# Graph filter convolution, normalisation and second graph layer over 64 graphs

A Trainium2 kernel in raw Bass, and a series of changes to it. Each change is traced through the code, then its result is given.

The kernel treats 64 graphs as 32 pairs, and every engine runs its own `step` function in which stages A, B1, B2, C1, N1, C2 and N2 work on pairs t, t-1, t-2, t-3, t-4, t-4 and t-5. On the compute engines `steps` writes out steps 0 to 5 and 30 to 36 with an integer `t` and runs steps 6 to 29 in a `Fori` of six steps per trip. Some buffers have three or six slots chosen by the pair number, while others, such as `Z`, `L2`, `S2` and the PSUM tensors `H` and `M`, are reused for every pair. Semaphores that rise once per pair order the engines, so a wait for a count such as `t + 1` stands for one pair's instruction having finished. A second, slower branch recomputes all pairs when `general` is positive.

## The inputs

The reference program's inputs, by name, type and shape:

~~~text
x: float32 [64, 128, 128]
adj: float32 [64, 128, 128]
L0_gnn_widths: float32 [20]
L0_gnn_offsets: float32 [20]
L0_gnn_w_in2f: float32 [128, 128]
L0_gnn_fw1: float32 [20, 128]
L0_gnn_fb1: float32 [128]
L0_gnn_fw2: float32 [128, 128]
L0_gnn_fb2: float32 [128]
L0_gnn_ow1: float32 [128, 128]
L0_gnn_ob1: float32 [128]
L0_gnn_ow2: float32 [128, 128]
L0_gnn_ob2: float32 [128]
L1_gnn_W: float32 [128, 128]
L1_gnn_b: float32 [128]
~~~

## The kernel

This version passes the check below. Parts that the changes do not touch are left out, as marked.

~~~python
import math
from contextlib import ExitStack
import concourse.bass as bass
from concourse import mybir
F32 = mybir.dt.float32
BF16 = mybir.dt.bfloat16
U32 = mybir.dt.uint32
I32 = mybir.dt.int32
ALU = mybir.AluOpType
ACT = mybir.ActivationFunctionType
AX = mybir.AxisListType
B, N, C, R = 64, 128, 128, 20
PAIRS = B // 2
G = 2
TAB = 34
MAIN = 5
SLOTS = G * (MAIN + 1)
GROUPS, PER = SLOTS // 4, 4
RING = 3
UNROLL = 2 * RING
FIRST = 2 * C + 4 + R
PACKED = FIRST + 4 * C
CUTOFF = 5.0
LN2 = math.log(2.0)
CLAMP = 40.0
EPS = 1e-5
MAGIC = 1.5 * 2.0 ** 23
COS = [(-1.0) ** k * (math.pi / 10) ** (2 * k) / math.factorial(2 * k) for k in range(7)]
GRAPH_OF = [0, 0, 0, 0, 0, 0, 1, 1, 1, 1, 1, 1]
def build(nc, x, xT, adj, adjT, weights, biases, out):
    ctx = ExitStack()
    with ctx:
        def sb(name, shape, dt=F32):
            return ctx.enter_context(nc.sbuf_tensor(name, shape, dt))
        def pb(name, shape):
            return ctx.enter_context(nc.psum_tensor(name, shape, F32))
        def sem(name):
            return ctx.enter_context(nc.semaphore(name))
# ... lines 39 to 67 left out
        ADJ = sb("ADJ", [N, UNROLL, G * N])
        XT = sb("XT", [C, RING, G * N])
        KEY = sb("KEY", [N, G, N])
        KEY2 = sb("KEY2", [N, G, N])
        IDX = sb("IDX", [N, G, 16], U32)
        over = sb("over", [N, G, 16 - MAIN])
        cnt = sb("cnt", [N, RING, G], BF16)
        end = sb("end", [N, G])
        SEL = sb("SEL", [N, G, N])
        SELa = sb("SELa", [N, G, N])
        rel = sb("rel", [N, G])
        mask = sb("mask", [N, G, 16])
        picked = sb("picked", [N, G, 2, 16])
        SV = sb("SV", [N, RING, 2, SLOTS])
        RC = sb("RC", [N, RING, SLOTS])
        VB = sb("VB", [N, SLOTS, 32])
        usq = sb("usq", [N, SLOTS])
        acc = sb("acc", [N, SLOTS])
        live = sb("live", [N, SLOTS])
        YT = sb("YT", [N, RING, 2 * G, C + TAB])
        M0 = sb("M0", [N, RING, G * N])
        YW0 = sb("YW0", [N, RING, G, C])
        SQ = sb("SQ", [N, GROUPS * N])
        FT = sb("FT", [N, RING, GROUPS * N])
        negs = sb("negs", [N, G * N])
        news = sb("news", [N, 8])
        flags = sb("flags", [N, 8])
        E = sb("E", [C, PER, GROUPS * N])
        S = sb("S", [C, RING, PER, GROUPS * N])
        P = sb("P", [N, GROUPS, PER * C])
        OH = sb("OH", [N, SLOTS, N])
        AGG = sb("AGG", [C, G * N])
        X = sb("X", [N, RING, G * C])
        XB = sb("XB", [N, RING, G * C])
        HM = sb("HM", [C, G * N])
        L2 = sb("L2", [C, G * N])
        S2 = sb("S2", [C, G * N])
        Z = sb("Z", [N, G * C])
        st = sb("st", [N, 2, G, 6])
# ... lines 107 to 111 left out
        ADN = sb("ADN", [N, RING, G * N])
# ... lines 113 to 116 left out
        U = sb("U", [N, G * C])
        V = sb("V", [N, G * C])
        Z2 = sb("Z2", [N, G * C])
        OUT = sb("OUT", [N, RING, G * C])
# ... lines 121 to 130 left out
        H = pb("H", [N, PER, 512])
        Wb = [pb(f"Wb{k}", [N, PER * C]) for k in range(2)]
        AG = pb("AG", [N, 512])
        M = pb("M", [N, 512])
        HH = H[:, :, 0:GROUPS * N]
        T1, T2, T3, T4 = (H[:, k, 0:G * N].rearrange("p (g c) -> p g c", g=G) for k in range(4))
        RANK = M[:, 504:506]
        GO = M[:, 0:G * (C + TAB)].rearrange("p (g c) -> p g c", g=G)
        def pair(t):
            return t.rearrange("p (g c) -> p g c", g=G)
        w_dma = sem("w_dma")
# ... lines 142 to 150 left out
        pe_c2 = sem("pe_c2")
        v_setup = sem("v_setup")
        loadA = [sem(f"loadA{r}") for r in range(UNROLL)]
        loadX = [sem(f"loadX{r}") for r in range(RING)]
        loadD = [sem(f"loadD{r}") for r in range(RING)]
        stored = [sem(f"stored{r}") for r in range(RING)]
        names = ("key_ready top8_ready key2_ready top16_ready over_ready idx_ready cnt_ready news_ready rank_mm rank_ready sela_ready sel_ready "
                 "y_mm y_ready gather_mm yo_ready rel_ready mask_ready picked_ready slots_ready vb_ready "
                 "m0_ready yw0_ready rc_ready bcast_mm sq_ready f_ready neg_ready h_mm hb_mm e_ready s_ready "
                 "agg_mm agg_ready ow1_mm e2_ready s2_ready ow2_mm xb_ready z_ready "
                 "x1_ready a2_mm ns_ready a2_ready out_mm rn_ready u_ready v_ready z2_ready out_ready "
                 "flags_ready st_ready mv_ready rs_ready shift_ready").split()
        s = {k: sem(k) for k in names}
        w_mm = [sem(f"w_mm{g}") for g in range(GROUPS)]
        p_ready = [sem(f"p_ready{g}") for g in range(GROUPS)]
        oh_ready = [sem(f"oh_ready{g}") for g in range(GROUPS)]
        scat_mm = [sem(f"scat_mm{g}") for g in range(GROUPS)]
        oh_pool = [sem(f"oh_pool{g}") for g in range(GROUPS)]
        own = sem("own")
        flag_v = sem("flag_v")
        flag_pe = sem("flag_pe")
        flag_ready = sem("flag_ready")
        g_load = sem("g_load")
        g_stored = sem("g_stored")
        g_pair_done = sem("g_pair_done")
        gnames = ("rc y_mm y_ready pick bcast f h_mm hm l s w_mm p scat add agg "
                  "ow1_mm hm_ready l2_ready s2_ready ow2_mm z_ready xb_ready "
                  "x1_ready a2_mm ns_ready a2_ready out_mm rn_ready u_ready v_ready out_ready mv_ready rs_ready shift_ready").split()
        gs = {k: sem("g_" + k) for k in gnames}
        def wait(eng, which, value):
            if not isinstance(value, int) or value > 0:
                eng.wait_ge(which, value)
        block = ctx.enter_context(nc.Block())
        LAG = {"A": 0, "B1": 1, "B2": 2, "C1": 3, "N1": 4, "C2": 4, "N2": 5}
        AHEAD = 2
        def steps(eng, step, lag=LAG["N2"]):
            first = lag + 1
            rolls = (PAIRS - first) // UNROLL
            for t in range(first):
                step(t, t // UNROLL, t % UNROLL)
            with eng.Fori(0, rolls) as q:
                for k in range(UNROLL):
                    c = first + k
                    step(q * UNROLL + c, q + c // UNROLL, c % UNROLL)
            for t in range(first + UNROLL * rolls, PAIRS + lag):
                step(t, t // UNROLL, t % UNROLL)
        def on(t, stage):
            return not isinstance(t, int) or 0 <= t - LAG[stage] < PAIRS
        def w_bank(r, g):
            return (GROUPS * r + g) % 2
        def slot(r, lag=0):
            return (r - lag) % RING
        def turn(cyc, r, lag, ring=RING):
            return cyc * (UNROLL // ring) + (r - lag) // ring, (r - lag) % ring
        def load_a(sp, n, r):
            wait(sp, s["y_mm"], n - 2)
            sp.dma_start(XT[:, slot(r), :], xT[n]).then_inc(loadA[r], 16)
            wait(sp, s["key_ready"], n - 5)
            wait(sp, s["m0_ready"], n - 5)
            wait(sp, s["neg_ready"], n - 5)
            wait(sp, s["a2_mm"], n - 5)
            sp.dma_start(ADJ[:, r, :], adjT[n]).then_inc(loadA[r], 16)
        def load_x(sp, n, r):
            wait(sp, s["xb_ready"], n - 2)
            sp.dma_start(X[:, r, :], x[n]).then_inc(loadX[r], 16)
        def load_d(sp, n, r):
            wait(sp, s["ns_ready"], n - 2)
            sp.dma_start(ADN[:, r, :], adj[n]).then_inc(loadD[r], 16)
        @block.sync
        def _(sp):
# ... lines 221 to 225 left out
            def step(t, cyc, r):
                def has(lag):
                    return not isinstance(t, int) or 0 <= t - lag < PAIRS
                if has(0) and not (isinstance(t, int) and t == 0):
                    load_a(sp, t, r)
                if has(LAG["B2"]):
                    load_x(sp, t - LAG["B2"], slot(r, LAG["B2"]))
                if has(LAG["C2"]):
                    load_d(sp, t - LAG["C2"], slot(r, LAG["C2"]))
                lag = LAG["N2"] + AHEAD
                if has(lag):
                    rr = turn(cyc, r, lag)[1]
                    wait(sp, s["out_ready"], t - lag + 1)
                    sp.dma_start(out[t - lag], OUT[:, rr, :]).then_inc(stored[rr], 16)
            steps(sp, step, LAG["N2"] + AHEAD)
            for r in range(RING):
                sp.wait_ge(stored[r], 16 * ((PAIRS - r + RING - 1) // RING))
            sp.wait_ge(flag_ready, 1)
            general = sp.value_load(flag_i[0:1, 0:1], min_val=0, max_val=1)
            with sp.If(general > 0):
                with sp.Fori(0, PAIRS) as n:
                    sp.dma_start(ADJ[:, 0, :], adjT[n]).then_inc(g_load, 16)
                    sp.dma_start(ADN[:, 0, :], adj[n]).then_inc(g_load, 16)
                    sp.dma_start(XT[:, 0, :], xT[n]).then_inc(g_load, 16)
                    sp.dma_start(X[:, 0, :], x[n]).then_inc(g_load, 16)
                    sp.wait_ge(gs["out_ready"], n + 1)
                    sp.dma_start(out[n], OUT[:, 0, :]).then_inc(g_stored, 16)
                    sp.wait_ge(g_stored, n * 16 + 16)
                    sp.sem_inc(g_pair_done, 1)
                sp.nop()
        POOL_HOT = range(7, 12)
        def one_hot(eng, q, idx, w):
            return eng.tensor_scalar(OH[:, q, :], iota[:], idx, w, ALU.is_equal, ALU.mult)
        @block.gpsimd
        def _(pool):
            nc.gpsimd.iota(iota_i[:], pattern=[[1, N]], base=0, channel_multiplier=0).then_inc(pool_consts, 1)
            nc.gpsimd.iota(part_i[:], pattern=[[1, 1]], base=0, channel_multiplier=1).then_inc(pool_consts, 1)
            pool.wait_ge(c_dma, 32)
            def step(t, cyc, r):
                if on(t, "B2"):
                    wait(pool, scat_mm[1], t - 2)
                    wait(pool, scat_mm[2], t - 2)
                    c, rr = turn(cyc, r, 2)
                    wait(pool, loadX[rr], c * 16 + 16)
                    wait(pool, s["z_ready"], t - 4)
                    nc.gpsimd.tensor_tensor(pair(XB[:, rr, :]), pair(X[:, rr, :]),
                                            ob2_bc.unsqueeze(1).broadcast_to([N, G, C]), ALU.add).then_inc(s["xb_ready"], 1)
                    for q in POOL_HOT:
                        last = one_hot(nc.gpsimd, q, SV[:, rr, 1, q:q + 1], RC[:, rr, q:q + 1])
                        if q % PER == PER - 1:
                            last.then_inc(oh_pool[q // PER], 1)
                if on(t, "C2"):
                    rr = slot(r, 4)
                    wait(pool, s["v_ready"], t - 3)
                    wait(pool, s["out_ready"], t - 4)
                    nc.gpsimd.tensor_tensor(Z2[:], V[:], X1[:, rr, :], ALU.add).then_inc(s["z2_ready"], 1)
                if on(t, "A"):
                    wait(pool, s["slots_ready"], t + 1)
                    val = SV[:, slot(r), 0, :]
                    nc.gpsimd.tensor_tensor(usq[:], val, val, ALU.mult)
                    nc.gpsimd.tensor_scalar(live[:], val, 0.0, None, ALU.is_gt)
                    nc.gpsimd.drain()
                    nc.gpsimd.tensor_scalar(acc[:], usq[:], COS[6], COS[5], ALU.mult, ALU.add)
                    for k in range(4, -1, -1):
                        nc.gpsimd.drain()
                        nc.gpsimd.tensor_tensor(acc[:], acc[:], usq[:], ALU.mult)
                        nc.gpsimd.drain()
                        nc.gpsimd.tensor_scalar(acc[:], acc[:], 1.0, COS[k], ALU.mult, ALU.add)
                    nc.gpsimd.drain()
                    nc.gpsimd.tensor_tensor(acc[:], acc[:], acc[:], ALU.mult)
                    nc.gpsimd.drain()
                    nc.gpsimd.tensor_tensor(RC[:, slot(r), :], acc[:], live[:], ALU.mult).then_inc(s["rc_ready"], 1)
                    if isinstance(t, int) and t == 0:
                        pool.wait_ge(v_setup, 1)
                    wait(pool, s["agg_mm"], t - 2)
                    wait(pool, s["y_ready"], t + 1)
                    nc.gpsimd.tensor_tensor(YW0[:, slot(r), :, :], YT[:, slot(r), 0:2 * G:2, 0:C],
                                            W0_bc[:].unsqueeze(1).broadcast_to([N, G, C]), ALU.mult).then_inc(s["yw0_ready"], 1)
                    nc.gpsimd.drain()
            steps(pool, step)
        def act_rstd(act, q, value, k0, k1):
            act.wait_ge(q["mv_ready"], value)
            nc.scalar.activation(lnv[:, k0:k1, :], mv[:, k0:k1, :, 1], ACT.Ln, bias=EPSC)
            nc.scalar.drain()
            nc.scalar.activation(rstd[:, k0:k1, :], lnv[:, k0:k1, :], ACT.Exp, scale=-0.5).then_inc(q["rs_ready"], 1)
        def act_norm(act, q, value, k, src, dst, done):
            act.wait_ge(q["shift_ready"], value)
            for g in range(G):
                last = nc.scalar.activation(dst[:, g * C:(g + 1) * C], src[:, g * C:(g + 1) * C], ACT.Identity,
                                            bias=shift[:, k, g:g + 1], scale=rstd[:, k, g:g + 1])
            last.then_inc(done, 1)
        def act_rowsum(act, q, n, rr):
            wait(act, q["rn_ready"], n)
            for g in range(G):
                last = nc.scalar.activation(scrap[:, g * N:(g + 1) * N], ADN[:, rr, g * N:(g + 1) * N], ACT.Identity, accum_out=ns[:, g:g + 1])
            last.then_inc(q["ns_ready"], 1)
        def act_a2(act, q, n):
            act.wait_ge(q["a2_mm"], n + 1)
            nc.scalar.copy(pair(A2[:]), T3).then_inc(q["a2_ready"], 1)
        @block.scalar
        def _(act):
            nc.scalar.preload_act_table_set("natural_log_exp_and_others")
            act.wait_ge(v_c0, 1)
            def w0_gauss():
                act.wait_ge(v_c1, 1)
                nc.scalar.activation(f0[:, 0:1], noff_c, ACT.Square)
                nc.scalar.drain()
                nc.scalar.activation(f0[:, 1:2], f0[:, 0:1], ACT.Exp, scale=coef_c).then_inc(a_c1, 1)
            def w0_soft():
                act.wait_ge(v_c2, 1)
                nc.scalar.activation(s0[:, 1:2], s0[:, 0:1], ACT.Exp)
                nc.scalar.drain()
                nc.scalar.activation(s0[:, 2:3], s0[:, 1:2], ACT.Ln, bias=0.5, scale=0.5).then_inc(a_c2, 1)
            def step(t, cyc, r):
                n1, n2 = on(t, "N1"), on(t, "N2")
                if on(t, "C1"):
                    act.wait_ge(s["agg_mm"], t - 2)
                    wait(act, s["ow1_mm"], t - 3)
                    nc.scalar.copy(AGG[:], AG[:, 0:G * N]).then_inc(s["agg_ready"], 1)
                if on(t, "A") or on(t, "C1"):
                    wait(act, s["flags_ready"], t)
                if on(t, "A"):
                    c, ra = turn(cyc, r, 0, UNROLL)
                    act.wait_ge(loadA[ra], c * 32 + 32)
                    nc.scalar.activation(negs[:], ADJ[:, ra, :], ACT.Relu, scale=-1.0,
                                         accum_out=news[:, 0:1]).then_inc(s["neg_ready"], 1)
                if on(t, "C2"):
                    c, rr = turn(cyc, r, 4)
                    act.wait_ge(loadD[rr], c * 16 + 16)
                    act_rowsum(act, s, t - 4, rr)
                if on(t, "A"):
                    act.wait_ge(s["y_mm"], t + 1)
                    wait(act, p_ready[2], t - 2)
                    nc.scalar.copy(YT[:, slot(r), 0:2 * G:2, 0:C], pair(M[:, 0:G * C])).then_inc(s["y_ready"], 1)
                if isinstance(t, int) and t == 0:
                    w0_gauss()
                    w0_soft()
                if n1 or n2:
                    act_rstd(act, s, t - 3, 0 if n1 else 1, 2 if n2 else 1)
                if on(t, "B1"):
                    act.wait_ge(s["h_mm"], t)
                    nc.scalar.activation(E[:, 0:2, :], HH[:, 0:2, :], ACT.Exp, bias=FB1)
                    act.wait_ge(s["hb_mm"], t)
                    nc.scalar.activation(E[:, 2:PER, :], HH[:, 2:PER, :], ACT.Exp, bias=FB1).then_inc(s["e_ready"], 1)
                if n1:
                    act_norm(act, s, t - 3, 0, Z, X1[:, slot(r, 4), :], s["x1_ready"])
                if n2:
                    c, rr = turn(cyc, r, 5)
                    if not isinstance(t, int) or t - 5 >= RING:
                        act.wait_ge(stored[rr], c * 16)
                    act_norm(act, s, t - 3, 1, Z2, OUT[:, rr, :], s["out_ready"])
                if on(t, "C1"):
                    act.wait_ge(s["ow1_mm"], t - 2)
                    nc.scalar.activation(pair(L2[:]), T1, ACT.Exp, bias=OB1, accum_out=news[:, 5:6]).then_inc(s["e2_ready"], 1)
                    wait(act, s["ow2_mm"], t - 3)
                    act.wait_ge(s["e2_ready"], t - 2)
                    nc.scalar.activation(S2[:], L2[:], ACT.Ln, bias=0.5, scale=0.5).then_inc(s["s2_ready"], 1)
                if on(t, "A"):
                    act.wait_ge(s["gather_mm"], t + 1)
                    nc.scalar.copy(YT[:, slot(r), 1:2 * G:2, :], GO).then_inc(s["yo_ready"], 1)
                if on(t, "C2"):
                    act_a2(act, s, t - 4)
                if on(t, "B1"):
                    act.wait_ge(s["e_ready"], t)
                    nc.scalar.activation(S[:, slot(r, 1), :, :], E[:], ACT.Ln, bias=0.5, scale=0.5).then_inc(s["s_ready"], 1)
                if on(t, "A"):
                    act.wait_ge(s["slots_ready"], t + 1)
                    wait(act, s["bcast_mm"], t)
                    nc.scalar.copy(VB[:], SV[:, slot(r), 0, :].unsqueeze(2).broadcast_to([N, SLOTS, 32])).then_inc(s["vb_ready"], 1)
                    act.wait_ge(s["bcast_mm"], t + 1)
                    nc.scalar.activation(SQ[:], M[:, 0:GROUPS * N], ACT.Square, bias=noff_c).then_inc(s["sq_ready"], 1)
                    nc.scalar.drain()
                    nc.scalar.activation(FT[:, slot(r), :], SQ[:], ACT.Exp, scale=coef_c).then_inc(s["f_ready"], 1)
            steps(act, step)
            act.wait_ge(flag_ready, 1)
            general = act.value_load(flag_i[0:1, 0:1], min_val=0, max_val=1)
            with act.If(general > 0):
                with act.Fori(0, PAIRS) as n:
                    act.wait_ge(g_load, n * 64 + 64)
                    for g in range(G):
                        act.wait_ge(gs["y_mm"], n * 2 + (g + 1))
                        nc.scalar.copy(YT[:, 0, 0, 0:C], M[:, 0:C]).then_inc(gs["y_ready"], 1)
                        with act.Fori(0, N // PER) as i:
                            m = n * (G * N // PER) + i + g * (N // PER)
                            act.wait_ge(gs["bcast"], m + 1)
                            nc.scalar.activation(SQ[:, 0:N], M[:, 0:N], ACT.Square, bias=noff_c)
                            nc.scalar.drain()
                            nc.scalar.activation(FT[:, 0, 0:N], SQ[:, 0:N], ACT.Exp, scale=coef_c).then_inc(gs["f"], 1)
                            act.wait_ge(gs["hm"], m + 1)
                            nc.scalar.activation(E[:, :, 0:N], E[:, :, 0:N], ACT.Exp)
                            nc.scalar.drain()
                            nc.scalar.activation(E[:, :, 0:N], E[:, :, 0:N], ACT.Ln, bias=0.5, scale=0.5).then_inc(gs["l"], 1)
                    act.wait_ge(gs["hm_ready"], n + 1)
                    nc.scalar.activation(L2[:], HM[:], ACT.Exp)
                    nc.scalar.drain()
                    nc.scalar.activation(L2[:], L2[:], ACT.Ln, bias=0.5, scale=0.5).then_inc(gs["l2_ready"], 1)
                    act_rstd(act, gs, n * 2 + 1, 0, 1)
                    act_norm(act, gs, n * 2 + 1, 0, Z, X1[:, 0, :], gs["x1_ready"])
# ... lines 424 to 427 left out
                act.nop()
        def v_residual(v, q, n, rr):
            v.wait_ge(q["ow2_mm"], n + 1)
            v.wait_ge(q["xb_ready"], n + 1)
            nc.vector.tensor_tensor(pair(Z[:]), T2, pair(XB[:, rr, :]), ALU.add).then_inc(q["z_ready"], 1)
        def v_stats(src, k):
            for g in range(G):
                last = nc.vector.bn_stats(st[:, k, g, :], src[:, g * C:(g + 1) * C])
            return last
        def v_moments(k):
            for g in range(G):
                last = nc.vector.bn_aggr(mv[:, k, g, :], st[:, k, g, :])
            return last
        def v_shift(v, q, value, k0, k1):
            v.wait_ge(q["rs_ready"], value)
            nc.vector.scalar_tensor_tensor(shift[:, k0:k1, :], mv[:, k0:k1, :, 0], -1.0, rstd[:, k0:k1, :],
                                           ALU.mult, ALU.mult).then_inc(q["shift_ready"], 1)
        def v_rn(v, q, n):
            v.wait_ge(q["ns_ready"], n + 1)
            nc.vector.reciprocal(rn[:], ns[:]).then_inc(q["rn_ready"], 1)
        def v_scale(v, q, n):
            v.wait_ge(q["rn_ready"], n + 1)
            v.wait_ge(q["out_mm"], n + 1)
            for g in range(G):
                last = nc.vector.scalar_tensor_tensor(U[:, g * C:(g + 1) * C], T4[:, g, :], rn[:, g:g + 1], bL_bc,
                                                      ALU.mult, ALU.add)
            last.then_inc(q["u_ready"], 1)
        def v_leaky(v, q, n):
            v.wait_ge(q["u_ready"], n + 1)
            nc.vector.scalar_tensor_tensor(V[:], U[:], 0.01, U[:], ALU.mult, ALU.max).then_inc(q["v_ready"], 1)
        @block.vector
        def _(v):
# ... lines 460 to 473 left out
            def columns():
                v.wait_ge(w_dma, 16)
                nc.vector.tensor_scalar(noff_c, noff_c, -1.0, None, ALU.mult)
                nc.vector.tensor_tensor(coef_c, width_c, width_c, ALU.mult)
                nc.vector.tensor_scalar(FB1L, FB1, LN2, None, ALU.subtract)
                nc.vector.tensor_scalar(OB1L, OB1, LN2, None, ALU.subtract)
                nc.vector.drain()
                nc.vector.reciprocal(coef_c, coef_c)
                nc.vector.drain()
                nc.vector.tensor_scalar(coef_c, coef_c, -0.5, None, ALU.mult).then_inc(v_c1, 1)
            def w0_hidden():
                v.wait_ge(pe_c1, 1)
                nc.vector.tensor_scalar(s0[:, 0:1], AG[:, 0:1], FB1, CLAMP, ALU.add, ALU.min).then_inc(v_c2, 1)
            def w0_columns():
                v.wait_ge(a_c2, 1)
                nc.vector.scalar_tensor_tensor(s0[:, 3:4], AG[:, 0:1], FB1L, s0[:, 2:3], ALU.add, ALU.max)
                nc.vector.drain()
                nc.vector.tensor_scalar(S2[:, 0:N], ones[:], s0[:, 3:4], None, ALU.mult).then_inc(v_c2, 1)
            def w0_rows():
                v.wait_ge(c_dma, 32)
                v.wait_ge(pe_c2, 1)
                nc.vector.tensor_tensor(W0_bc[:], AG[:, 0:C], b2_bc, ALU.add)
                nc.vector.drain().then_inc(v_setup, 1)
# ... lines 497 to 517 left out
            def times_y(t, r, rr, g):
                v.wait_ge(w_mm[g], t - 1)
                wait(v, scat_mm[g], t - 2)
                y = YT[:, rr, :, 0:C]
                if g != 1:
                    y = YT[:, rr, g, 0:C].unsqueeze(1).broadcast_to([N, PER, C])
                nc.vector.tensor_tensor(P[:, g, :].rearrange("p (t c) -> p t c", t=PER),
                                        Wb[w_bank(r, g)][:].rearrange("p (t c) -> p t c", t=PER), y, ALU.mult).then_inc(p_ready[g], 1)
            def hot(rr, q):
                last = one_hot(nc.vector, q, SV[:, rr, 1, q:q + 1], RC[:, rr, q:q + 1])
                if q % PER == PER - 1 or q + 1 in POOL_HOT:
                    last.then_inc(oh_ready[q // PER], 1)
            def step(t, cyc, r):
                a, b2, c1, n1, c2, n2 = (on(t, k) for k in ("A", "B2", "C1", "N1", "C2", "N2"))
                ra, rb = slot(r), slot(r, 2)
                tab = YT[:, ra, 0:2 * G:2, C:C + TAB]
                ovt = YT[:, ra, 1:2 * G:2, C:C + TAB]
                c, rd = turn(cyc, r, 0, UNROLL)
                if a:
                    v.wait_ge(loadA[rd], c * 32 + 32)
                    nc.vector.scalar_tensor_tensor(KEY[:], pair(ADJ[:, rd, :]), CUTOFF, pair(ADJ[:, rd, :]),
                                                   ALU.is_lt, ALU.mult).then_inc(s["key_ready"], 1)
                if n1:
                    v.wait_ge(s["z_ready"], t - 3)
                    last = v_stats(Z, 0)
                if n2:
# ... lines 544 to 547 left out
                if a:
                    v.wait_ge(s["key_ready"], t + 1)
                    wait(v, s["agg_mm"], t - 2)
                    nc.vector.tensor_scalar(M0[:, ra, :], ADJ[:, rd, :], 0.0, None, ALU.is_equal).then_inc(s["m0_ready"], 1)
                    for g in range(G):
                        last = nc.vector.max(tab[:, g, 0:8], KEY[:, g, :])
# ... lines 554 to 590 left out
                    last.then_inc(s["top16_ready"], 1)
                if b2:
                    hot(rb, 3)
                    times_y(t, r, rb, 0)
                if a:
                    v.wait_ge(s["top16_ready"], t + 1)
                    nc.vector.tensor_scalar(over[:], tab[:, :, MAIN:16], 0.0, None, ALU.is_gt).then_inc(s["over_ready"], 1)
                if n1 or n2:
                    v_shift(v, s, t - 3, 0 if n1 else 1, 2 if n2 else 1)
                if a:
                    v.wait_ge(s["over_ready"], t + 1)
                    with nc.allow_low_precision(reason="whole numbers up to 11"):
                        nc.vector.tensor_reduce(cnt[:, ra, :], over[:], AX.X, ALU.add).then_inc(s["cnt_ready"], 1)
                if isinstance(t, int) and t == 1:
                    w0_rows()
                if a:
                    for g in range(G):
                        last = nc.vector.max_index(IDX[:, g, 8:16], tab[:, g, 8:16], KEY2[:, g, :])
                    last.then_inc(s["idx_ready"], 1)
                    nc.vector.tensor_copy(news[:, 1:3], tab[:, :, 15])
                if b2:
                    times_y(t, r, rb, 1)
# ... lines 613 to 628 left out
                if a:
                    v.wait_ge(s["sela_ready"], t + 1)
                    wait(v, s["gather_mm"], t)
                    for g in range(G):
                        last = nc.vector.scalar_tensor_tensor(SEL[:, g, :], iota[:], end[:, g:g + 1], SELa[:, g, :],
                                                              ALU.is_lt, ALU.mult)
                    last.then_inc(s["sel_ready"], 1)
                    nc.vector.tensor_scalar(news[:, 3:5], end[:], float(N), None, ALU.subtract).then_inc(s["news_ready"], 1)
                if isinstance(t, int) and t == 0:
                    w0_columns()
# ... lines 639 to 643 left out
                if a:
                    v.wait_ge(s["yo_ready"], t + 1)
                    nc.vector.tensor_scalar(rel[:], ovt[:, :, 32], part5[:, 0:1], -1.0, ALU.subtract, ALU.mult).then_inc(s["rel_ready"], 1)
                    for g, q in ((0, 0), (1, 8)):
# ... lines 648 to 651 left out
                if a:
                    v.wait_ge(s["rel_ready"], t + 1)
                    nc.vector.tensor_tensor(mask[:], iota[:, 0:16].unsqueeze(1).broadcast_to([N, G, 16]),
                                            rel[:].unsqueeze(2).broadcast_to([N, G, 16]), ALU.is_equal).then_inc(s["mask_ready"], 1)
                if a or c1:
                    if a:
                        v.wait_ge(s["news_ready"], t + 1)
                        v.wait_ge(s["neg_ready"], t + 1)
                    if c1:
                        v.wait_ge(s["e2_ready"], t - 2)
                    nc.vector.tensor_tensor(flags[:, 0:6], flags[:, 0:6], news[:, 0:6], ALU.max).then_inc(s["flags_ready"], 1)
                if c2:
                    v_rn(v, s, t - 4)
                if a:
                    v.wait_ge(s["mask_ready"], t + 1)
                    nc.vector.tensor_tensor(picked[:], ovt[:, :, 0:32].rearrange("p g (k c) -> p g k c", k=2),
                                            mask[:].unsqueeze(2).broadcast_to([N, G, 2, 16]), ALU.mult).then_inc(s["picked_ready"], 1)
                if a:
                    v.wait_ge(s["picked_ready"], t + 1)
                    nc.vector.tensor_reduce(SV[:, ra, :, 5:8:2].rearrange("p k g -> p g k"), picked[:],
                                            AX.X, ALU.add).then_inc(s["slots_ready"], 1)
                if c1:
                    v_residual(v, s, t - 3, slot(r, 3))
                if c2:
                    v_scale(v, s, t - 4)
                    wait(v, s["z2_ready"], t - 4)
                    v_leaky(v, s, t - 4)
            steps(v, step)
            nc.vector.drain()
            nc.vector.tensor_scalar(flags[:, 5:6], flags[:, 5:6], math.exp(CLAMP), None, ALU.subtract)
            nc.vector.drain()
# ... lines 683 to 689 left out
            with v.If(general > 0):
                with v.Fori(0, PAIRS) as n:
                    v.wait_ge(g_load, n * 64 + 64)
                    nc.vector.tensor_scalar(g_k[:], ADJ[:, 0, :], 0.1, MAGIC, ALU.mult, ALU.add)
# ... lines 694 to 711 left out
                    nc.vector.tensor_tensor(pair(XB[:, 0, :]), pair(X[:, 0, :]),
                                            ob2_bc.unsqueeze(1).broadcast_to([N, G, C]), ALU.add).then_inc(gs["xb_ready"], 1)
                    nc.vector.drain()
                    for g in range(G):
# ... lines 716 to 738 left out
                    nc.vector.drain().then_inc(gs["agg"], 1)
                    v.wait_ge(gs["ow1_mm"], n + 1)
                    nc.vector.tensor_scalar(pair(HM[:]), T1, OB1, CLAMP, ALU.add, ALU.min).then_inc(gs["hm_ready"], 1)
                    v.wait_ge(gs["l2_ready"], n + 1)
                    nc.vector.scalar_tensor_tensor(pair(S2[:]), T1, OB1L, pair(L2[:]), ALU.add, ALU.max).then_inc(gs["s2_ready"], 1)
                    v_residual(v, gs, n, 0)
                    nc.vector.drain()
# ... lines 746 to 760 left out
        def mm(o, w, m, start=True, stop=True):
            return nc.tensor.matmul(o, w, m, start=start, stop=stop)
        def pe_ow1(pe, q, n):
            for g in range(G):
                last = mm(T1[:, g, :], ow1s, AGG[:, g * N:(g + 1) * N])
            last.then_inc(q["ow1_mm"], 1)
        def pe_ow2(pe, q, n):
            pe.wait_ge(q["s2_ready"], n + 1)
            for g in range(G):
                last = mm(T2[:, g, :], S2[:, g * N:(g + 1) * N], ow2s)
            last.then_inc(q["ow2_mm"], 1)
        def pe_agg2(pe, q, n, rr, ra):
            pe.wait_ge(q["x1_ready"], n + 1)
            for g in range(G):
                last = mm(T3[:, g, :], X1[:, rr, g * C:(g + 1) * C], ADJ[:, ra, g * N:(g + 1) * N])
            last.then_inc(q["a2_mm"], 1)
        def pe_out(pe, q, n):
            pe.wait_ge(q["a2_ready"], n + 1)
            for g in range(G):
                last = mm(T4[:, g, :], A2[:, g * N:(g + 1) * N], WTs)
            last.then_inc(q["out_mm"], 1)
        def filter_out(rr, g, src, W):
            mm(W, ones_h[:], b2_rows[:].rearrange("p t c -> p (t c)"), stop=False)
            for t in range(PER):
                last = mm(W[:, t * C:(t + 1) * C], src[:, rr, t, g * N:(g + 1) * N], fw2s, start=False, stop=(t == PER - 1))
            return last
        @block.tensor
        def _(pe):
            pe.wait_ge(v_c0, 1)
            pe.wait_ge(w_dma, 16)
            def w0_out():
                pe.wait_ge(v_c2, 2)
                pe.wait_ge(c_dma, 32)
                mm(AG[:, 0:C], S2[:, 0:N], fw2s).then_inc(pe_c2, 1)
            def hidden(rr, i0, i1):
                for i in range(i0, i1):
                    last = mm(H[:, i, 0:GROUPS * N], fw1s[32 * i:32 * i + R, :], FT[32 * i:32 * i + R, rr, :])
                return last
            def w_group(t, r, rr, g):
                pe.wait_ge(s["s_ready"], t - 1)
                if g == 2:
                    pe.wait_ge(p_ready[0], t - 1)
                else:
                    wait(pe, p_ready[g + 1], t - 2)
                filter_out(rr, g, S, Wb[w_bank(r, g)][:]).then_inc(w_mm[g], 1)
            def scatter(t, rr, g):
                pe.wait_ge(p_ready[g], t - 1)
                if PER * g not in POOL_HOT:
                    pe.wait_ge(oh_ready[g], t - 1)
                if PER * g + PER - 1 in POOL_HOT:
                    pe.wait_ge(oh_pool[g], t - 1)
                for i in range(PER):
                    q = PER * g + i
                    h = GRAPH_OF[q]
                    if q == MAIN + 1:
                        zeros(t, rr, 0)
                    last = mm(AG[:, h * N:(h + 1) * N], P[:, g, i * C:(i + 1) * C], OH[:, q, :],
                              start=(q in (0, MAIN + 1)), stop=False)
                last.then_inc(scat_mm[g], 1)
            def zeros(t, rr, h):
                return mm(AG[:, h * N:(h + 1) * N], YW0[:, rr, h, :], M0[:, rr, h * N:(h + 1) * N], start=False)
            def rank(t, r):
                pe.wait_ge(s["cnt_ready"], t + 1)
                pe.wait_ge(s["y_ready"], t + 1)
                mm(RANK, upper[:], cnt[:, slot(r), :]).then_inc(s["rank_mm"], 1)
            def gather(t, r):
                pe.wait_ge(s["sel_ready"], t + 1)
                pe.wait_ge(s["rank_ready"], t + 1)
                for g in range(G):
                    last = mm(GO[:, g, :], SEL[:, g, :], YT[:, slot(r), 2 * g, :])
                last.then_inc(s["gather_mm"], 1)
            def step(t, cyc, r):
                early = isinstance(t, int) and t < 2
                r1, r2, r4 = slot(r, 1), slot(r, 2), slot(r, 4)
                if isinstance(t, int) and t == 2:
                    pe.wait_ge(v_setup, 2)
                if on(t, "B2"):
                    w_group(t, r, r2, 0)
                if on(t, "A"):
                    c, ra = turn(cyc, r, 0, UNROLL)
                    pe.wait_ge(loadA[ra], c * 32 + 32)
                    wait(pe, s["sq_ready"], t)
                    for g in range(G):
                        last = mm(M[:, g * C:(g + 1) * C], XT[:, slot(r), g * N:(g + 1) * N], win)
                    last.then_inc(s["y_mm"], 1)
                wait(pe, s["z_ready"], min(t - 3, PAIRS) if isinstance(t, int) else t - 3)
                wait(pe, s["u_ready"], t - 4)
                if early:
                    if t == 0:
                        pe.wait_ge(a_c1, 1)
# ... lines 851 to 858 left out
                if on(t, "B2"):
                    w_group(t, r, r2, 1)
                if early:
                    if t == 1:
                        gather(t, r)
                if on(t, "B1"):
                    hidden(r1, 2, PER).then_inc(s["hb_mm"], 1)
                if on(t, "B2"):
                    wait(pe, s["agg_ready"], t - 2)
                    scatter(t, r2, 0)
                if on(t, "A") and not early:
                    rank(t, r)
                if on(t, "B2"):
                    w_group(t, r, r2, 2)
                if on(t, "B1") and (on(t, "C1") or on(t, "C2")):
                    pe.wait_ge(s["e_ready"], t)
                if on(t, "C1"):
                    pe.wait_ge(s["agg_ready"], t - 2)
                    pe_ow1(pe, s, t - 3)
                if on(t, "C2"):
                    pe_agg2(pe, s, t - 4, r4, turn(cyc, r, 4, UNROLL)[1])
                if on(t, "A") and not early:
                    gather(t, r)
                if on(t, "B2"):
                    pe.wait_ge(s["yw0_ready"], t - 1)
                    pe.wait_ge(s["m0_ready"], t - 1)
                    scatter(t, r2, 1)
                if on(t, "C1"):
                    pe_ow2(pe, s, t - 3)
                if on(t, "C2"):
                    pe_out(pe, s, t - 4)
                if on(t, "B2"):
                    scatter(t, r2, 2)
                if on(t, "A"):
                    pe.wait_ge(s["yo_ready"], t + 1)
                    pe.wait_ge(s["vb_ready"], t + 1)
                    for g in range(GROUPS):
# ... lines 896 to 898 left out
                if on(t, "B2"):
                    zeros(t, r2, 1).then_inc(s["agg_mm"], 1)
            steps(pe, step)
            pe.wait_ge(flag_v, 1)
# ... lines 903 to 905 left out
            with pe.If(general > 0):
                with pe.Fori(0, PAIRS) as n:
                    pe.wait_ge(g_load, n * 64 + 64)
                    for g in range(G):
# ... lines 910 to 931 left out
def kernel(**inputs):
# ... lines 933 to 936 left out
    def pairs(a):
        return a.reshape(PAIRS, G, N, N).transpose(0, 2, 1, 3).reshape(PAIRS, N, G * N)
    def col(a):
        return a.reshape(-1, 1)
    given = {k.replace("_gnn", ""): _np.asarray(v) for k, v in inputs.items()}
    x, adj, fw1 = given["x"], given["adj"], given["L0_fw1"]
    def strips(a, fill):
        return _np.pad(a, ((0, 32 - R), (0, 0)), constant_values=fill)[None].repeat(N // 32, 0).reshape(N, a.shape[1])
# ... lines 945 to 957 left out
    for name, a in layouts.items():
        a = _np.ascontiguousarray(a)
        arrays[f"in_{name}"] = a
        args.append(nc.dram_tensor(f"in_{name}", a.shape, _mybir.dt.from_np(a.dtype), kind="ExternalInput").ap())
    args.append(nc.dram_tensor("result", (PAIRS, N, G * C), _mybir.dt.float32, kind="ExternalOutput").ap())
# ... lines 963 to 967 left out
~~~

## The check

Each version is built for the chip and then run in the instruction-level simulator with its race detector on. The run must end, and the outputs must be finite and agree with the reference within bounds. A version can fail by a data race (a PSUM bank conflict among them), a semaphore race, a deadlock, NaN or inf, wrong values, a read of memory that it has not written, or a refusal by the build. The simulator fills memory that was never written with NaN and refuses most reads of bytes that still belong to an earlier tile.

## Change 1, to the kernel above

This one passes the check and is taken as given; a later change starts from it.

~~~diff
--- before.py
+++ after.py
@@ -336,8 +336,19 @@
                 nc.scalar.activation(s0[:, 1:2], s0[:, 0:1], ACT.Exp)
                 nc.scalar.drain()
                 nc.scalar.activation(s0[:, 2:3], s0[:, 1:2], ACT.Ln, bias=0.5, scale=0.5).then_inc(a_c2, 1)
+            def soft(t):
+                act.wait_ge(s["ow1_mm"], t - 2)
+                nc.scalar.activation(pair(L2[:]), T1, ACT.Exp, bias=OB1, accum_out=news[:, 5:6]).then_inc(s["e2_ready"], 1)
+                wait(act, s["ow2_mm"], t - 3)
+                act.wait_ge(s["e2_ready"], t - 2)
+                nc.scalar.activation(S2[:], L2[:], ACT.Ln, bias=0.5, scale=0.5).then_inc(s["s2_ready"], 1)
+            def overflow_rows(t, r):
+                act.wait_ge(s["gather_mm"], t + 1)
+                nc.scalar.copy(YT[:, slot(r), 1:2 * G:2, :], GO).then_inc(s["yo_ready"], 1)
             def step(t, cyc, r):
                 n1, n2 = on(t, "N1"), on(t, "N2")
+                early = isinstance(t, int) and t < 2
+                late = isinstance(t, int) and t > PAIRS + 1
                 if on(t, "C1"):
                     act.wait_ge(s["agg_mm"], t - 2)
                     wait(act, s["ow1_mm"], t - 3)
~~~

## Change 2, on top of change 1

~~~diff
--- before.py
+++ after.py
@@ -355,6 +355,8 @@
                     nc.scalar.copy(AGG[:], AG[:, 0:G * N]).then_inc(s["agg_ready"], 1)
                 if on(t, "A") or on(t, "C1"):
                     wait(act, s["flags_ready"], t)
+                if on(t, "C1") and late:
+                    soft(t)
                 if on(t, "A"):
                     c, ra = turn(cyc, r, 0, UNROLL)
                     act.wait_ge(loadA[ra], c * 32 + 32)
@@ -371,11 +373,14 @@
                 if isinstance(t, int) and t == 0:
                     w0_gauss()
                     w0_soft()
+                    overflow_rows(t, r)
                 if n1 or n2:
                     act_rstd(act, s, t - 3, 0 if n1 else 1, 2 if n2 else 1)
                 if on(t, "B1"):
                     act.wait_ge(s["h_mm"], t)
                     nc.scalar.activation(E[:, 0:2, :], HH[:, 0:2, :], ACT.Exp, bias=FB1)
+                    if early:
+                        overflow_rows(t, r)
                     act.wait_ge(s["hb_mm"], t)
                     nc.scalar.activation(E[:, 2:PER, :], HH[:, 2:PER, :], ACT.Exp, bias=FB1).then_inc(s["e_ready"], 1)
                 if n1:
@@ -385,15 +390,10 @@
                     if not isinstance(t, int) or t - 5 >= RING:
                         act.wait_ge(stored[rr], c * 16)
                     act_norm(act, s, t - 3, 1, Z2, OUT[:, rr, :], s["out_ready"])
-                if on(t, "C1"):
-                    act.wait_ge(s["ow1_mm"], t - 2)
-                    nc.scalar.activation(pair(L2[:]), T1, ACT.Exp, bias=OB1, accum_out=news[:, 5:6]).then_inc(s["e2_ready"], 1)
-                    wait(act, s["ow2_mm"], t - 3)
-                    act.wait_ge(s["e2_ready"], t - 2)
-                    nc.scalar.activation(S2[:], L2[:], ACT.Ln, bias=0.5, scale=0.5).then_inc(s["s2_ready"], 1)
-                if on(t, "A"):
-                    act.wait_ge(s["gather_mm"], t + 1)
-                    nc.scalar.copy(YT[:, slot(r), 1:2 * G:2, :], GO).then_inc(s["yo_ready"], 1)
+                if on(t, "C1") and not late:
+                    soft(t)
+                if on(t, "A") and not early:
+                    overflow_rows(t, r)
                 if on(t, "C2"):
                     act_a2(act, s, t - 4)
                 if on(t, "B1"):
@@ -540,6 +540,7 @@
                     last.then_inc(oh_ready[q // PER], 1)
             def step(t, cyc, r):
                 a, b2, c1, n1, c2, n2 = (on(t, k) for k in ("A", "B2", "C1", "N1", "C2", "N2"))
+                late = isinstance(t, int) and t > PAIRS + 1
                 ra, rb = slot(r), slot(r, 2)
                 tab = YT[:, ra, 0:2 * G:2, C:C + TAB]
                 ovt = YT[:, ra, 1:2 * G:2, C:C + TAB]
@@ -608,6 +609,9 @@
                     nc.vector.tensor_scalar(over[:], tab[:, :, MAIN:16], 0.0, None, ALU.is_gt).then_inc(s["over_ready"], 1)
                 if n1 or n2:
                     v_shift(v, s, t - 3, 0 if n1 else 1, 2 if n2 else 1)
+                if c1 and late:
+                    wait(v, s["x1_ready"], t - 3)
+                    v_residual(v, s, t - 3, slot(r, 3))
                 if a:
                     v.wait_ge(s["over_ready"], t + 1)
                     with nc.allow_low_precision(reason="whole numbers up to 11"):
@@ -681,7 +685,7 @@
                     v.wait_ge(s["picked_ready"], t + 1)
                     nc.vector.tensor_reduce(SV[:, ra, :, 5:8:2].rearrange("p k g -> p g k"), picked[:],
                                             AX.X, ALU.add).then_inc(s["slots_ready"], 1)
-                if c1:
+                if c1 and not late:
                     v_residual(v, s, t - 3, slot(r, 3))
                 if c2:
                     v_scale(v, s, t - 4)
@@ -842,6 +846,7 @@
                 last.then_inc(s["gather_mm"], 1)
             def step(t, cyc, r):
                 early = isinstance(t, int) and t < 2
+                late = isinstance(t, int) and t > PAIRS + 1
                 r1, r2, r4 = slot(r, 1), slot(r, 2), slot(r, 4)
                 if isinstance(t, int) and t == 2:
                     pe.wait_ge(v_setup, 2)
~~~

The change moves the overflow copy earlier in steps 0 and 1, and `soft` and `v_residual` earlier in the last step with a C1 stage. Two things are to be checked: whether the waits on `x1_ready` and `ow2_mm` ahead of `v_residual` can be met in the new order, and whether `gather_mm` reaches its count in step 1 without needing `e_ready`.

`late` needs t > 33 and C1 needs t - 3 < 32, so the moved work is step 34, pair 31. There `v_shift` raises `shift_ready` to 31 ahead of the new wait for `x1_ready` at 31. The scalar `act_norm` needs that 31, and the moved `soft` before it needs `ow1_mm` at 32 and `ow2_mm` at 31. `pe_ow1` waits for `agg_ready` at 32, raised by the `AGG` copy ahead of `soft`. Then `pe_agg2` takes `x1_ready` at 31 and `pe_ow2` takes `s2_ready` at 32, giving `ow2_mm` 32. No link needs the waiting `v_residual`, and `Z` is written only after `act_norm` has read it.

In step 1 the tensor program issues `gather(t, r)` ahead of `hidden(r1, 2, PER).then_inc(s["hb_mm"], 1)`. Its wait on `e_ready` requires C1 or C2, both off at t = 1. The scalar program now waits for `gather_mm` at 2 and then `hb_mm` at 1, matching that order, and has already issued the `y_ready` copy.

Each pair is copied once: t = 0 after `w0_soft()`, t = 1 under `early`, later pairs under `not early`. In step 0 no other scalar instruction stood between the old place and the new one. The moved `soft` still stands behind the wait for `flags_ready` at 34, so `news[:, 5:6]` is rewritten after step 33's read of it.

Verdict: it passes the check.

Result: the version passed the check.

## Change 3, on top of change 2

~~~diff
--- before.py
+++ after.py
@@ -610,7 +610,6 @@
                 if n1 or n2:
                     v_shift(v, s, t - 3, 0 if n1 else 1, 2 if n2 else 1)
                 if c1 and late:
-                    wait(v, s["x1_ready"], t - 3)
                     v_residual(v, s, t - 3, slot(r, 3))
                 if a:
                     v.wait_ge(s["over_ready"], t + 1)
@@ -891,6 +890,8 @@
                 if on(t, "C1"):
                     pe.wait_ge(s["agg_ready"], t - 2)
                     pe_ow1(pe, s, t - 3)
+                    if late:
+                        pe_ow2(pe, s, t - 3)
                 if on(t, "C2"):
                     pe_agg2(pe, s, t - 4, r4, turn(cyc, r, 4, UNROLL)[1])
                 if on(t, "A") and not early:
@@ -899,7 +900,7 @@
                     pe.wait_ge(s["yw0_ready"], t - 1)
                     pe.wait_ge(s["m0_ready"], t - 1)
                     scatter(t, r2, 1)
-                if on(t, "C1"):
+                if on(t, "C1") and not late:
                     pe_ow2(pe, s, t - 3)
                 if on(t, "C2"):
                     pe_out(pe, s, t - 4)
~~~

The change removes the wait on `x1_ready` before the late `v_residual` and, in that step, issues `pe_ow2` right after `pe_ow1`. Two things are to be checked: whether `act_norm` has finished reading the previous pair's `Z` before `v_residual` writes it, and whether `s2_ready` reaches the count `pe_ow2` waits for without anything the tensor engine issues later.

The late C1 step is t = 34 alone, since 34 > 33 and 34 - 3 = 31 < 32. There `act_norm(act, s, t - 3, 0, Z, ...)` reads pair 30's `Z` after waiting only for `shift_ready` at 31, and raises `x1_ready` to 31 when done. The vector program raises `shift_ready` to 31 in `v_shift` and goes straight on to `v_residual` for pair 31, which waits for `ow2_mm` and `xb_ready` at 32. Neither is raised by `act_norm`.

On the scalar engine `soft(t)` stands near the top of the step, ahead of `act_norm`. It needs `ow1_mm` at 32 from the `pe_ow1` just issued and `ow2_mm` at 31 from step 33, and then raises `s2_ready` to 32. `pe_ow2` therefore needs nothing issued later, and it now precedes `pe_agg2`, whose wait for `x1_ready` used to stand in front of it.

So `ow2_mm` can be 32 while `x1_ready` is still 30. The write of pair 31's `Z` and the read of pair 30's become free together, with no wait either way: a data race on `Z`, and pair 30's `X1` can be built from pair 31's sums.

Verdict: it fails with a data race.

Result: the version failed with a data race.

~~~text
RaceCondition: Single-core race (core 0)
READ(Z) without proper synchronization with prior op WRITE(Z) which is DVE instruction #1777, but this READ is only synchronized with DVE instructions through #1776.
Prior Instruction I-3196 : DVE TensorTensor wait:S[xb_ready]>=32 out=[dt.float32@Z_set:[[256, 128], [1, 256]]] in=[dt.float32@H_set+512:[[2048, 128], [1, 256]], dt.float32@XB_set+256:[[768, 128], [1, 256]]] op=AluOpType.add  update:S[z_ready]++1
Current Instruction I-1701 : ACT Activation wait:S[shift_ready]>=31 out=[dt.float32@X1_set:[[768, 128], [1, 128]]] in=[dt.float32@Z_set:[[256, 128], [1, 128]], dt.float32@shift_set:[[4, 128], [1, 1]], dt.float32@rstd_set:[[4, 128], [1, 1]], 0] func=ActivationFunctionType.Identity 
~~~

## Change 4, on top of change 2

~~~diff
--- before.py
+++ after.py
@@ -685,7 +685,7 @@
                     v.wait_ge(s["picked_ready"], t + 1)
                     nc.vector.tensor_reduce(SV[:, ra, :, 5:8:2].rearrange("p k g -> p g k"), picked[:],
                                             AX.X, ALU.add).then_inc(s["slots_ready"], 1)
-                if c1 and not late:
+                if c1:
                     v_residual(v, s, t - 3, slot(r, 3))
                 if c2:
                     v_scale(v, s, t - 4)
@@ -891,6 +891,8 @@
                 if on(t, "C1"):
                     pe.wait_ge(s["agg_ready"], t - 2)
                     pe_ow1(pe, s, t - 3)
+                    if late:
+                        pe_ow2(pe, s, t - 3)
                 if on(t, "C2"):
                     pe_agg2(pe, s, t - 4, r4, turn(cyc, r, 4, UNROLL)[1])
                 if on(t, "A") and not early:
@@ -899,7 +901,7 @@
                     pe.wait_ge(s["yw0_ready"], t - 1)
                     pe.wait_ge(s["m0_ready"], t - 1)
                     scatter(t, r2, 1)
-                if on(t, "C1"):
+                if on(t, "C1") and not late:
                     pe_ow2(pe, s, t - 3)
                 if on(t, "C2"):
                     pe_out(pe, s, t - 4)
~~~

The change drops `not late` from the later call of `v_residual`, keeping the earlier late call, and issues `pe_ow2` right after `pe_ow1` in that step. Two things are to be checked: whether `s2_ready` can arrive before `pe_agg2` is issued, and whether each pair writes `Z` and raises `z_ready` once, so that a wait on `z_ready` covers every write of `Z`.

In step 34, the one late C1 step, the scalar program runs `soft(t)` ahead of `act_norm`. `soft` waits for `ow1_mm` at 32, raised by the `pe_ow1` just issued, and for `ow2_mm` at 31, raised in step 33. It then raises `s2_ready` to 32, so `pe_ow2` can be issued before `pe_agg2`. The kept wait for `x1_ready` at 31 still holds the early `v_residual` until pair 30's `Z` has been read.

The vector program calls `v_residual(v, s, t - 3, slot(r, 3))` under `if c1 and late:`, and at t = 34 `if c1:` is true as well, so it calls it again near the end of the step. Both calls are for pair 31 and write all of `Z`. The second waits for `ow2_mm` and `xb_ready` at 32, which the first already passed; neither says the first write has ended.

`z_ready` goes to 32 and then 33 for 32 pairs, so step 35's wait for 32 covers only the first write. The two writes of `Z` are unordered, a data race. Both add the same `T2` and `XB` slot, so a chip would store equal sums; the check's ordering rule is what breaks.

Verdict: it fails with a data race.

Result: the version failed with a data race.

~~~text
RaceCondition: Single-core race (core 0)
WRITE(Z) without proper synchronization with prior op WRITE(Z) which is DVE instruction #1777, but this WRITE is only synchronized with DVE instructions through #1776.
Prior Instruction I-3197 : DVE TensorTensor wait:S[xb_ready]>=32 out=[dt.float32@Z_set:[[256, 128], [1, 256]]] in=[dt.float32@H_set+512:[[2048, 128], [1, 256]], dt.float32@XB_set+256:[[768, 128], [1, 256]]] op=AluOpType.add  update:S[z_ready]++1
Current Instruction I-3204 : DVE TensorTensor wait:S[xb_ready]>=32 out=[dt.float32@Z_set:[[256, 128], [1, 256]]] in=[dt.float32@H_set+512:[[2048, 128], [1, 256]], dt.float32@XB_set+256:[[768, 128], [1, 256]]] op=AluOpType.add  update:S[z_ready]++1
~~~
